# A change to a kernel

A Trainium2 kernel in raw Bass. Each change is traced through the code before it is run; then its result is given, and at the end why.

## The inputs

From the reference program:

~~~python
kernel_name = 'mk_decoder_postln_d1_seqx_r8_2a3434'
~~~

The reference program's inputs, by name, type and shape:

~~~text
x: float32 [4, 256, 256]
ctx_2048: float32 [4, 512, 256]
mask_BxS2_bk0: bool [4, 512]
L0_attn_Wq: float32 [2048, 256]
L0_attn_Wk: float32 [2048, 256]
L0_attn_Wv: float32 [2048, 256]
L0_attn_Wg: float32 [2048, 256]
L0_attn_Wo: float32 [256, 2048]
L0_attn_Ws1: float32 [16, 256]
L0_attn_Ws2: float32 [1024, 16]
L0_attn_bs2: float32 [1024]
L0_attn_g_norm_weight: float32 [128]
L0_ffn_router_weight: float32 [256]
L0_ffn_router_bias: float32 [1]
L0_ffn_w1: float32 [256, 1024]
L0_ffn_b1: float32 [1024]
L0_ffn_w2: float32 [1024, 256]
L0_ffn_b2: float32 [256]
~~~

## The kernel

This version passes the check below. Parts that the changes do not touch are left out, as marked.

~~~python
import numpy as np
import concourse.bass as bass
from concourse import mybir
from contextlib import ExitStack
F32 = mybir.dt.float32
F32R = mybir.dt.float32r
U8 = mybir.dt.uint8
I32 = mybir.dt.int32
ALU = mybir.AluOpType
ACT = mybir.ActivationFunctionType
AX = mybir.AxisListType.X
B, T, D = 4, 256, 256
H, DK, M, R = 16, 128, 64, 16
S2 = 512
DFF = 1024
P = 128
KT = D // P
TT = T // P
PAIRS = H // 2
UNITS = PAIRS * B
MT = S2 // P
FT = DFF // P
CLAMP = 32.0
EPS = 1e-5
NEG = -1e30
C_COS, C_SIN, C_TRI, C_ID, C_ONES, C_ONECOL, C_HALF, C_END = 0, 256, 512, 640, 768, 896, 897, 905
V_GN, V_B1, V_RW, V_RB, V_B2, V_END = 0, 1, 9, 265, 266, 522
W_QK, W_S, W_END = 1024, KT * 1024, KT * 1024 + 128
def decoder_layer(nc, x_tok, x_feat, w_pairs, wo_pairs, ws1, consts, vectors, ctx_feat, ctx_tok,
                  mask, w1, w2, out):
    ctx = ExitStack()
    with ctx:
        def sb(name, shape, dt=F32):
            return ctx.enter_context(nc.sbuf_tensor(name, shape, dt))
        def sem(name):
            return ctx.enter_context(nc.semaphore(name))
# ... lines 37 to 118 left out
        ps = ctx.enter_context(nc.psum_tensor("ps", [P, 8, 512], F32))
# ... lines 120 to 132 left out
        pe_q, pe_k, pe_s, pe_vg, pe_est, pe_c, pe_a, pe_p, pe_qet, pe_w2, pe_o, pe_ogt, pe_wo = (
            sem("pe_" + n) for n in ("q", "k", "s", "vg", "est", "c", "a", "p", "qet", "w2", "o", "ogt", "wo"))
        ac_swq, ac_swk, ac_at, ac_ogh, ac_es, ac_exp, ac_val, ac_qet, ac_th, ac_est, ac_wt, ac_sq = (
            sem("ac_" + n) for n in ("swq", "swk", "at", "ogh", "es", "exp", "val", "qet", "th", "est", "wt", "sq"))
# ... lines 137 to 139 left out
        ve_sum, ve_gate, ve_enz, ve_wt, ve_acc = (sem("ve_" + n) for n in ("sum", "gate", "enz", "wt", "acc"))
# ... lines 141 to 162 left out
        def after(eng, semaphore, count):
            if not isinstance(count, int) or count > 0:
                eng.wait_ge(semaphore, count)
        def over_main(eng, step):
            step(0, 0, 0)
            with eng.Fori(0, PAIRS - 1) as i:
                for b in range(1, B):
                    step(4 * i + b, i, b)
                step(4 * i + 4, i + 1, 0)
            for b in range(1, B):
                step(4 * (PAIRS - 1) + b, PAIRS - 1, b)
        SCORE_BANK, H_BANK = (1, 0), (3, 7, 2, 6)
        OUT_PARTS = [(b, slice(0, TT)) for b in range(B - 1)] + [(B - 1, slice(tt, tt + 1)) for tt in range(TT)]
        def is_last(u):
            return isinstance(u, int) and u == UNITS - 1
        def is_first(u):
            return isinstance(u, int) and u == 0
        def has_next_pair(p):
            return not (isinstance(p, int) and p == PAIRS - 1)
        with nc.Block() as block:
            @block.sync
# ... lines 184 to 214 left out
            def _(pe):
                def passes(o, pairs, first=True, last=True):
                    ops = [x for (ah, al, bh, bl) in pairs for x in ((ah, bh), (ah, bl), (al, bh))]
                    for n, (a, b) in enumerate(ops):
                        mm = pe.matmul(o, a, b, start=first and n == 0, stop=last and n == len(ops) - 1)
                    return mm
                def project_qk(n, p, b):
# ... lines 222 to 250 left out
                def slots(n, p, b):
                    after(pe, ve_sc, n)
                    if b == 0:
                        pe.wait_ge(w_s, p + 1)
                    for tt in range(TT):
                        t = slice((b * TT + tt) * P, (b * TT + tt + 1) * P)
                        mm = pe.matmul(ps_s[:, tt * P:(tt + 1) * P], s1[:, t], ws2[:, :], start=True, stop=True)
                    mm.then_inc(pe_s, 1)
# ... lines 259 to 273 left out
                def scores(u):
                    pe.wait_ge(po_qr, u + 1)
                    pe.wait_ge(po_kr, u + 1)
                    after(pe, ve_wt, 2 * u)
                    for h in range(2):
                        a = h * T
                        pe.matmul(ps_aw[:, h, 0:T], kr[:, a:a + P], qr[:, a:a + T], start=True, stop=True)
                        pe.matmul(ps_aw[:, h, T:T + P], kr[:, a + P:a + T], qr[:, a + P:a + T], start=True, stop=True).then_inc(pe_a, 1)
                def slot_scores(u):
                    pe.wait_ge(ve_at, 2 * u + 2)
                    after(pe, ac_qet, u)
                    for h in range(2):
                        m = slice(h * M, (h + 1) * M)
                        pe.matmul(ps_p[:, h * M:(h + 1) * M], at[:, h, 0:P], es[:, 0, m], start=True, stop=True)
                        pe.matmul(ps_p[:, (2 + h) * M:(3 + h) * M], at[:, h, P:T], es[:, 0, m], start=True, stop=False)
                        mm = pe.matmul(ps_p[:, (2 + h) * M:(3 + h) * M], at[:, h, T:T + P], es[:, 1, m], start=False, stop=True)
                    mm.then_inc(pe_p, 1)
                def turn_probs(u):
                    pe.wait_ge(po_qe, u + 1)
                    for tt in range(TT):
                        mm = pe.transpose(ps_qet[:, tt * P:(tt + 1) * P], qe[:, tt, :], ident)
                    mm.then_inc(pe_qet, 1)
                def token_weights(u, b):
                    pe.wait_ge(ac_qet, u + 1)
                    pe.wait_ge(ac_est, u + 1)
                    if not is_last(u):
                        pe.wait_ge(ve_sc, u + 2)
                    for h in range(2):
                        m = slice(h * M, (h + 1) * M)
                        e = esT[m, b % 2, :]
                        pe.matmul(ps_aw[:, h, 0:T], e[:, 0:P], qeT[m, 0:T], start=True, stop=True)
                        pe.matmul(ps_aw[:, h, T:T + P], e[:, P:T], qeT[m, P:T], start=True, stop=True).then_inc(pe_w2, 1)
# ... lines 306 to 318 left out
                def turn_outputs(u):
                    pe.wait_ge(ve_og, u + 1)
                    if is_last(u):
                        pe.wait_ge(ac_est, u + 1)
                    else:
                        pe.wait_ge(ac_est, u + 2)
                    for g in range(4):
                        mm = pe.transpose(ps_ogt[:, g * P:(g + 1) * P], og[:, g, :], ident)
                    mm.then_inc(pe_ogt, 1)
                def project_out(u, p, b):
# ... lines 329 to 332 left out
                    if not is_last(u):
                        if isinstance(u, int) and u == UNITS - 2:
                            pe.wait_ge(ac_val, u + 2)
                            pe.wait_ge(ac_th, u + 2)
# ... lines 337 to 347 left out
                def slot_inner(c):
                    bank, t = S1_CHUNKS[c]
                    passes(ps[:, bank, 0:t.stop - t.start], [(ws1h[:, k, :], ws1l[:, k, :], xh[:, k, t], xl[:, k, t]) for k in range(KT)]).then_inc(s1_mm, 1)
# ... lines 351 to 367 left out
                def turn_x1(b):
                    pe.wait_ge(t_x1, b + 1)
                    if b == 0:
                        pe.wait_ge(ve_qcos, UNITS)
                    else:
                        pe.wait_ge(t_prob, TT * b)
                    for tt in range(TT):
                        for k in range(KT):
                            mm = pe.transpose(ps[:, 0, (tt * KT + k) * P:(tt * KT + k + 1) * P], acc[:, b * TT + tt, k * P:(k + 1) * P], ident)
                    mm.then_inc(t_x1T, 1)
                def memory_scores(b, tt):
                    pe.wait_ge(t_x1Ts, b + 1)
                    if b == 0 and tt == 0:
                        pe.wait_ge(ve_enz, UNITS)
                        pe.wait_ge(mask_ok, 1)
                    if b > 0:
                        pe.wait_ge(t_prob, TT * b)
                    o = ps[:, SCORE_BANK[tt], :]
                    pe.matmul(o, one_r[:, :], mneg[:, b, :], start=True, stop=False)
                    for k in range(KT):
                        mm = pe.matmul(o, x1T[:, tt, k, :], ctxf[:, b, k, :], start=False, stop=(k == KT - 1))
                    mm.then_inc(t_sc, 1)
                def turn_memory(b):
# ... lines 391 to 393 left out
                    for tt in range(TT):
                        pe.wait_ge(t_prob, TT * b + tt + 1)
                        if b > 0 and tt == 0:
                            pe.wait_ge(t_gelu, FT * (b - 1) + 2)
                        if b == 1 and tt == 1:
                            pe.wait_ge(ve_acc, UNITS)
                        if b > 1 and tt == 1:
                            pe.wait_ge(t_x3, b - 1)
                        for m in range(MT):
                            mm = pe.transpose(ps[:, 3 + tt, m * P:(m + 1) * P], prob[:, tt, m * P:(m + 1) * P], ident)
                        mm.then_inc(t_pT, 1)
                def readout(b):
                    for tt in range(TT):
                        pe.wait_ge(t_pTs[tt], b + 1)
                        if tt == 0:
                            after(pe, t_x2p, b)
                        for m in range(MT):
                            mm = pe.matmul(ps[:, 5, tt * D:(tt + 1) * D], probT[:, tt, m, :], ctxt[:, b, m, :], start=(m == 0), stop=(m == MT - 1))
                    mm.then_inc(t_r, 1)
                def turn_x2(b):
                    pe.wait_ge(t_x2, b + 1)
                    for k in range(KT):
                        for tt in range(TT):
                            mm = pe.transpose(ps[:, 6, (k * TT + tt) * P:(k * TT + tt + 1) * P], acc[:, b * TT + tt, k * P:(k + 1) * P], ident)
                    mm.then_inc(t_x2T, 1)
# ... lines 419 to 431 left out
                def down(b, tt, tiles=range(FT)):
                    bank = 5 if b == B - 1 and tt == 0 else 4
                    if bank == 5:
                        pe.wait_ge(t_x2p, B)
                    elif b == B - 1:
                        pe.wait_ge(t_x3, B - 1)
                    for f in tiles:
                        pe.wait_ge(t_gelu, FT * b + f + 1)
                        mm = pe.matmul(ps[:, bank, tt * D:(tt + 1) * D], hT[:, f, tt * P:(tt + 1) * P], w2s[:, f, :], start=(f == 0), stop=(f == FT - 1))
                    if tiles[-1] == FT - 1 and (tt == TT - 1 or b == B - 1):
                        mm.then_inc(t_y, 1)
                def step(u, p, b):
                    nb = (b + 1) % B
                    np_ = p + 1 if b == B - 1 and has_next_pair(p) else p
                    scores(u)
                    if is_last(u):
                        memory_scores(0, 0)
                    else:
                        project_qk(u + 1, np_, nb)
                    slot_scores(u)
                    if not is_first(u):
# ... lines 453 to 455 left out
                    else:
                        if is_first(u):
                            pe.wait_ge(s1_ok, 2)
                        slots(u + 1, np_, nb)
                        project_vg(u + 1, np_, nb)
                    turn_probs(u)
                    if not is_last(u):
                        slot_sums(u + 1)
                    token_weights(u, b)
                    if not is_first(u):
                        project_out(u - 1, p - 1 if b == 0 else p, (b - 1) % B)
                    if b == 2 and not has_next_pair(p):
                        turn_x1(0)
                    outputs(u, b)
# ... lines 470 to 473 left out
                turn_outputs(UNITS - 1)
                memory_scores(1, 0)
                memory_scores(1, 1)
                turn_x2(0)
                project_out(UNITS - 1, PAIRS - 1, B - 1)
                for b in range(B - 1):
                    hidden(b)
                    turn_memory(b + 1)
                    if b + 2 < B:
                        turn_x1(b + 2)
                    readout(b + 1)
                    down(b, 0)
                    if b + 2 < B:
                        down(b, 1)
                        turn_x2(b + 1)
                        memory_scores(b + 2, 0)
                        memory_scores(b + 2, 1)
                    else:
                        down(b, 1, range(FT // 2))
                        turn_x2(b + 1)
                        down(b, 1, range(FT // 2, FT))
                hidden(B - 1)
                down(B - 1, 0)
                down(B - 1, 1)
            @block.scalar
            def _(act):
                def copy(o, i):
                    return act.activation(o, i, ACT.Copy)
                def swap(n, src, dst, done, ready, used):
                    act.wait_ge(ready, n + 1)
                    after(act, used, n)
                    copy(dst[0:64, :], src[64:128, :])
                    copy(dst[64:128, :], src[0:64, :]).then_inc(done, 1)
                def exp_slots(n):
                    act.wait_ge(ve_sc, n + 1)
                    after(act, pe_p, n)
                    act.activation(es[:, :, :], sc[:, :].rearrange("p (a m) -> p a m", a=TT), ACT.Exp).then_inc(ac_es, 1)
                    after(act, pe_c, n)
                    act.wait_ge(ac_es, n + 1)
                    copy(esh[:, :, :], es[:, :, :]).then_inc(ac_esh, 1)
                def values(n, b):
                    act.wait_ge(pe_vg, n + 1)
                    after(act, pe_o, n - 1)
                    copy(val[:, b % 2, :, :], ps_vg[:, :, 0:256]).then_inc(ac_val, 1)
                def tanh_gate(n):
                    act.wait_ge(pe_vg, n + 1)
                    after(act, ve_gate, n)
                    act.activation(th[:, :, :], ps_vg[:, :, 256:512], ACT.Tanh, scale=0.5).then_inc(ac_th, 1)
                def slots_turned(n, b):
                    act.wait_ge(pe_est, n + 1)
                    after(act, pe_w2, n - 1)
                    copy(esT[:, b % 2, :], ps_est).then_inc(ac_est, 1)
                def off_diagonal(u, dst, ready, used, done):
                    after(act, used, u)
                    for h in range(2):
                        act.wait_ge(ready, 2 * u + h + 1)
                        copy(dst[:, h, P:T], ps_aw[:, h, P:T]).then_inc(done, 1)
                def square(u):
                    act.wait_ge(pe_o, u + 1)
                    after(act, ve_ss, u)
                    act.activation(sq[:, :, :], ps_o.rearrange("p (a d) -> p a d", a=4), ACT.Square).then_inc(ac_sq, 1)
                def outputs_turned(u):
                    act.wait_ge(pe_ogt, u + 1)
                    after(act, pe_wo, u)
                    copy(ogh[:, :, :], ps_ogt.rearrange("p (a d) -> p a d", a=4)).then_inc(ac_ogh, 1)
                def split_qk(p):
                    act.wait_ge(ld_w, 16 * p + 16)
                    after(act, pe_k, 4 * p)
                    copy(wh[:, :, 0:512], raw_tiles[:, :, 0:512]).then_inc(w_hi, 1)
                def split_vg(p):
                    after(act, pe_vg, 4 * p)
                    copy(wh[:, :, 512:1024], raw_tiles[:, :, 512:1024]).then_inc(wv_hi, 1)
                    after(act, pe_s, 4 * p)
                    copy(ws2[:, :], wraw[:, W_S:W_END]).then_inc(ws_hi, 1)
                def split_wo(p):
                    act.wait_ge(ld_wo, 16 * p + 16)
                    after(act, pe_wo, 4 * p)
                    act.activation(woh[:, :, :], woraw[:, :, :], ACT.Copy, scale=gn[:, 0:1]).then_inc(wo_hi, 1)
                def inner_full(c):
                    bank, t = S1_CHUNKS[c]
                    act.wait_ge(s1_mm, c + 1)
                    act.activation(s1_raw[:, t], ps[:, bank, 0:t.stop - t.start], ACT.Identity,
                                   bias=con[:, C_ONECOL:C_ONECOL + 1]).then_inc(s1_full, 1)
                split_qk(0)
                act.wait_ge(ld_ws1, 16)
                copy(ws1h, ws1_raw).then_inc(ws1_hi, 1)
                act.wait_ge(ld_wv0, 32)
                split_vg(0)
                act.wait_ge(ld_xr, 16)
                copy(xh[:, :, T:B * T], xraw[:, :, T:B * T]).then_inc(x_hi, 1)
                swap(0, ps_q, swq, ac_swq, pe_q, ve_qsin)
                act.wait_ge(ld_con, 16)
                inner_full(0)
                act.wait_ge(s1_full, 1)
                copy(s1[:, 0:T], s1_raw[:, 0:T]).then_inc(s1_cp, 1)
                swap(0, ps_k, swk, ac_swk, ve_kcos, po_ksin)
                values(0, 0)
                tanh_gate(0)
                exp_slots(0)
                slots_turned(0, 0)
                inner_full(1)
                inner_full(2)
                act.wait_ge(s1_full, 3)
                copy(s1[:, T:B * T], s1_raw[:, T:B * T]).then_inc(s1_cp, 1)
                def exp_memory(b, tt):
                    act.wait_ge(t_nmax, TT * b + tt + 1)
                    if b > 0:
                        act.wait_ge(t_pT, TT * (b - 1) + tt + 1)
                    act.activation(prob[:, tt, :], ps[:, SCORE_BANK[tt], :], ACT.Exp, bias=nmax[:, b, tt:tt + 1],
                                   scale=float(D) ** -0.5, accum_out=psums[:, b, tt:tt + 1]).then_inc(t_prob, 1)
                def memory_turned(b):
                    act.wait_ge(t_pT, TT * b + 2)
                    after(act, t_r, b)
                    copy(probT[:, 1, :, :], ps[:, 4, :].rearrange("p (m t) -> p m t", m=MT)).then_inc(t_pTs[1], 1)
                def x2_turned(b):
                    act.wait_ge(t_x2T, b + 1)
                    act.wait_ge(pe_vg, UNITS)
                    copy(xh[:, :, b * T:(b + 1) * T], ps[:, 6, :].rearrange("p (k t) -> p k t", k=KT)).then_inc(t_x2h, 1)
                def gelu(b):
                    for f in range(FT):
                        act.wait_ge(t_h, (FT * b + f) // 2 + 1)
                        if f == 0:
                            after(act, t_y, b)
                        act.activation(hT[:, f, :], ps[:, H_BANK[f // 2], (f % 2) * T:(f % 2 + 1) * T], ACT.Gelu_apprx_tanh,
                                       bias=vec[:, V_B1 + f:V_B1 + f + 1]).then_inc(t_gelu, 1)
                def router(b):
                    act.wait_ge(t_rz, b + 1)
                    act.activation(rt[:, b, :], rz[:, b, :], ACT.Tanh, bias=halfrb[:, 0:1], scale=0.5).then_inc(t_rt, 1)
                def step(u, p, b):
                    nb = (b + 1) % B
                    if not is_first(u):
                        square(u - 1)
                    off_diagonal(u, at, pe_a, pe_p, ac_at)
                    if not is_last(u):
                        swap(u + 1, ps_q, swq, ac_swq, pe_q, ve_qsin)
                        swap(u + 1, ps_k, swk, ac_swk, ve_kcos, po_ksin)
                    if not is_first(u):
                        outputs_turned(u - 1)
                    act.wait_ge(po_okm, u + 1)
                    after(act, po_qe, u)
                    after(act, ve_sum, u)
                    act.activation(ee[:, :], okm[:, :], ACT.Exp, scale=float(DK) ** -0.5).then_inc(ac_exp, 1)
                    if not is_last(u):
                        exp_slots(u + 1)
                        values(u + 1, nb)
                    act.wait_ge(pe_qet, u + 1)
                    after(act, pe_w2, 2 * u)
                    copy(qeT[:, :], ps_qet).then_inc(ac_qet, 1)
                    if is_last(u):
                        exp_memory(0, 0)
                    else:
                        tanh_gate(u + 1)
                        slots_turned(u + 1, nb)
                    if b == 2 and has_next_pair(p):
                        split_qk(p + 1)
                    off_diagonal(u, wt, pe_w2, pe_o, ac_wt)
                    if is_last(u):
                        exp_memory(0, 1)
                    if b == 2 and has_next_pair(p):
                        split_vg(p + 1)
                    if b == 0:
                        if is_first(u):
                            act.wait_ge(gn_ok, 1)
                        split_wo(p)
                    if b == 2 and not has_next_pair(p):
                        act.wait_ge(ld_tail, 64)
                        act.wait_ge(pe_k, UNITS)
                        copy(w1h[:, :, 0:512], w1raw[:, :, 0:512]).then_inc(w1_hi, 1)
                        act.wait_ge(pe_vg, UNITS)
                        copy(w1h[:, :, 512:1024], w1raw[:, :, 512:1024]).then_inc(w1_hi, 1)
                over_main(act, step)
                square(UNITS - 1)
                memory_turned(0)
                outputs_turned(UNITS - 1)
                exp_memory(1, 0)
                x2_turned(0)
                exp_memory(1, 1)
                for b in range(B - 1):
                    gelu(b)
                    memory_turned(b + 1)
                    router(b)
                    x2_turned(b + 1)
                    if b + 2 < B:
                        exp_memory(b + 2, 0)
                        exp_memory(b + 2, 1)
                gelu(B - 1)
                router(B - 1)
            @block.vector
            def _(ve):
                tri2 = tri.unsqueeze(1).broadcast_to([P, 2, P])
                cos2 = cos.unsqueeze(1).broadcast_to([P, 2, T])
                sin2 = sin.unsqueeze(1).broadcast_to([P, 2, T])
                def heads(a):
                    return a.rearrange("p (h t) -> p h t", h=2)
                def groups(a, n=4):
                    return a.rearrange("p (g m) -> p g m", g=n)
                def diag(a):
                    return a.rearrange("p (c t) -> p c t", c=3)[:, 0:3:2, :]
                def times_cos(n, src, dst, ready, used, done):
                    ve.wait_ge(ready, n + 1)
                    after(ve, used, n)
                    ve.tensor_tensor(heads(dst[:, :]), heads(src), cos2, ALU.mult).then_inc(done, 1)
                def q_times_sin(n):
                    ve.wait_ge(ac_swq, n + 1)
                    after(ve, po_qr, n)
                    ve.tensor_tensor(heads(qsin[:, :]), heads(swq[:, :]), sin2, ALU.mult).then_inc(ve_qsin, 1)
                def causal(u, dst, ready, used, done):
                    after(ve, used, u)
                    for h in range(2):
                        ve.wait_ge(ready, 2 * u + h + 1)
                        ve.tensor_tensor(diag(dst[:, h, :]), diag(ps_aw[:, h, :]), tri2, ALU.mult).then_inc(done, 1)
                def clip(n):
                    ve.wait_ge(pe_s, n + 1)
                    after(ve, ac_es, n)
                    ve.tensor_scalar(sc[:, :], ps_s, CLAMP, -CLAMP, ALU.min, ALU.max).then_inc(ve_sc, 1)
                def low_es(n):
                    ve.wait_ge(ac_esh, n + 1)
                    after(ve, pe_c, n)
                    ve.tensor_tensor(esl[:, :, :], es[:, :, :], esh[:, :, :].bitcast(F32), ALU.subtract).then_inc(ve_esl, 1)
                def gates(n, b):
                    ve.wait_ge(ac_th, n + 1)
                    ve.scalar_tensor_tensor(out=gate[:, b % 2, :, :], in0=th[:, :, :], scalar=1.0,
                                            in1=ps_vg[:, :, 256:512], op0=ALU.add, op1=ALU.mult).then_inc(ve_gate, 1)
                def inverse_sums(n):
                    ve.wait_ge(pe_c, n + 1)
                    after(ve, po_qe, n)
                    ve.reciprocal(enz[:, :], ps_c).then_inc(ve_enz, 1)
                def mean_square(u):
                    ve.wait_ge(ac_sq, u + 1)
                    after(ve, ve_ze, u)
                    ve.tensor_reduce(ss[:, :], sq[:, :, :], AX, ALU.add).then_inc(ve_ss, 1)
                    ve.wait_ge(ve_sum, u + 1)
                    ve.scalar_tensor_tensor(out=zs[:, :], in0=sume[:, :], scalar=EPS, in1=sume[:, :],
                                            op0=ALU.mult, op1=ALU.mult).then_inc(ve_zs, 1)
                    ve.wait_ge(ve_ss, u + 1)
                    ve.wait_ge(ve_zs, u + 1)
                    after(ve, po_rstd, u)
                    ve.scalar_tensor_tensor(out=ze[:, :], in0=ss[:, :], scalar=1.0 / DK, in1=zs[:, :],
                                            op0=ALU.mult, op1=ALU.add).then_inc(ve_ze, 1)
                def gated(u, b):
                    ve.wait_ge(po_rstd, u + 1)
                    ve.wait_ge(ve_gate, u + 1)
                    after(ve, pe_ogt, u)
                    for g in range(4):
                        mm = ve.scalar_tensor_tensor(
                            out=og[:, g, :], in0=ps_o[:, g * P:(g + 1) * P], scalar=rstd[:, g:g + 1],
                            in1=gate[:, b % 2, g // 2, (g % 2) * DK:(g % 2 + 1) * DK], op0=ALU.mult, op1=ALU.mult)
                    mm.then_inc(ve_og, 1)
                def low_outputs(u):
                    ve.wait_ge(ac_ogh, u + 1)
                    after(ve, pe_wo, u)
                    ve.tensor_tensor(ogl[:, :, :], ps_ogt.rearrange("p (a d) -> p a d", a=4), ogh[:, :, :].bitcast(F32), ALU.subtract).then_inc(ve_ogl, 1)
                def accumulate(u, b):
                    src = ps[:, 4, :] if is_last(u) else ps_wo
                    ve.wait_ge(pe_wo, u + 1)
                    after(ve, ve_acc, u)
                    a = acc[:, b * TT:(b + 1) * TT, :]
                    ve.tensor_tensor(a, src.rearrange("p (a d) -> p a d", a=TT), a, ALU.add).then_inc(ve_acc, 1)
                def low_qk(p):
                    ve.wait_ge(w_hi, p + 1)
                    ve.tensor_tensor(wl[:, :, 0:512], raw_tiles[:, :, 0:512],
                                     wh[:, :, 0:512].bitcast(F32), ALU.subtract).then_inc(w_qk, 1)
                def low_ws2(p):
                    ve.wait_ge(ws_hi, p + 1)
                    ve.tensor_tensor(ws2[64:128, :], wraw[64:128, W_S:W_END], ws2[64:128, :].bitcast(F32), ALU.subtract).then_inc(w_s, 1)
                def low_wo(p):
                    ve.wait_ge(wo_hi, p + 1)
                    ve.scalar_tensor_tensor(out=wol[:, :, :], in0=woraw[:, :, :], scalar=gn[:, 0:1], in1=woh[:, :, :].bitcast(F32),
                                            op0=ALU.mult, op1=ALU.subtract).then_inc(w_wo, 1)
                def low_inner(t, n):
                    ve.wait_ge(s1_cp, n)
                    for q in (32, 96):
                        ins = ve.tensor_tensor(s1[q:q + 32, t], s1_raw[q:q + 32, t], s1[q:q + 32, t].bitcast(F32), ALU.subtract)
                    ins.then_inc(s1_ok, 1)
                def low_x(t):
                    ve.tensor_tensor(xl[:, :, t], xraw[:, :, t], xh[:, :, t].bitcast(F32), ALU.subtract).then_inc(x_ok, 1)
                ve.wait_ge(ld_xf, 16)
                ve.tensor_copy(xh[:, :, 0:T], xraw[:, :, 0:T]).then_inc(x0_hi, 1)
                ve.wait_ge(x0_hi, 1)
                low_x(slice(0, T))
                low_qk(0)
                ve.wait_ge(ws1_hi, 1)
                ve.tensor_tensor(ws1l, ws1_raw, ws1h.bitcast(F32), ALU.subtract).then_inc(ws1_ok, 1)
                low_ws2(0)
                m8 = mrow[:, :, :].bitcast(U8)
                ve.wait_ge(ld_mask, 16)
                ve.tensor_reduce(mval[:, :], m8, AX, ALU.max).then_inc(mval_ok, 1)
                ve.tensor_scalar(mneg[:, :, :], m8, -NEG, NEG, ALU.mult, ALU.add)
                ve.wait_ge(ld_con, 16)
                ve.tensor_copy(one_r[:, :], ones[0:1, :]).then_inc(mask_ok, 1)
# ... lines 764 to 766 left out
                times_cos(0, ps_k, kcos, pe_k, po_kr, ve_kcos)
                low_inner(slice(0, T), 1)
                q_times_sin(0)
                ve.wait_ge(pe_valid, 1)
                ve.tensor_copy(valid[:, :], ps[:, 7, 0:B]).then_inc(valid_ok, 1)
                clip(0)
                ve.wait_ge(x_hi, 1)
                low_x(slice(T, B * T))
                low_es(0)
                gates(0, 0)
                inverse_sums(0)
                ve.wait_ge(ld_vec, 16)
                ve.tensor_scalar(halfrb[:, :], vec[:, V_RB:V_RB + 1], 0.5, None, ALU.mult)
                ve.tensor_scalar(gn[:, :], vec[:, V_GN:V_GN + 1], 0.5, None, ALU.mult).then_inc(gn_ok, 1)
                ve.wait_ge(ld_xt, 16)
                ve.wait_ge(gn_ok, 1)
                def moments(b, eps, bn, st, mean, var, s_bn, s_st, s_mean, s_var, n=None, tiles=slice(0, TT)):
                    n = b if n is None else n
                    for tt in range(tiles.start, tiles.stop):
                        ins = ve.bn_stats(bn[:, tt, :], acc[:, b * TT + tt, :])
                    ins.then_inc(s_bn, 1)
                    ve.wait_ge(s_bn, n + 1)
                    ve.tensor_tensor(st[:, 0, tiles], bn[:, tiles, 1], bn[:, tiles, 4], ALU.add)
                    ve.tensor_tensor(st[:, 1, tiles], bn[:, tiles, 1], bn[:, tiles, 4], ALU.subtract)
                    ve.tensor_tensor(st[:, 2, tiles], bn[:, tiles, 2], bn[:, tiles, 5], ALU.add).then_inc(s_st, 1)
                    ve.wait_ge(s_st, n + 1)
                    ve.tensor_scalar(mean[:, b, tiles], st[:, 0, tiles], 0.5, None, ALU.mult)
                    ve.scalar_tensor_tensor(out=st[:, 3, tiles], in0=st[:, 1, tiles], scalar=0.25, in1=st[:, 1, tiles], op0=ALU.mult, op1=ALU.mult)
                    ve.tensor_scalar(st[:, 4, tiles], st[:, 2, tiles], 1.0 / D, eps, ALU.mult, ALU.add).then_inc(s_mean, 1)
                    ve.wait_ge(s_mean, n + 1)
                    ve.tensor_tensor(var[:, b, tiles], st[:, 3, tiles], st[:, 4, tiles], ALU.add).then_inc(s_var, 1)
                def normalise(b, dst, mean, root, s_root, s_out, n=None, tiles=slice(0, TT)):
                    ve.wait_ge(s_root, (b if n is None else n) + 1)
                    for tt in range(tiles.start, tiles.stop):
                        ins = ve.tensor_scalar(dst(tt), acc[:, b * TT + tt, :], mean[:, b, tt:tt + 1], root[:, b, tt:tt + 1], ALU.subtract, ALU.mult)
                    ins.then_inc(s_out, 1)
                def in_place(b):
                    return lambda tt: acc[:, b * TT + tt, :]
                def moments_x1(b):
                    ve.wait_ge(ve_acc, UNITS - B + b + 1)
                    moments(b, EPS, bn1, st1, mean1, var1, t_bn1, t_st1, t_mean1, t_var1)
                def norm_x1(b):
                    normalise(b, in_place(b), mean1, root1, t_root1, t_x1)
                def x1_turned(b):
                    ve.wait_ge(t_x1T, b + 1)
                    after(ve, t_sc, TT * b)
                    ve.tensor_copy(x1T[:, :, :, :], ps[:, 0, :].rearrange("p (a k t) -> p a k t", a=TT, k=KT)).then_inc(t_x1Ts, 1)
                def max_memory(b, tt):
                    ve.wait_ge(t_sc, TT * b + tt + 1)
                    ve.tensor_reduce(smax[:, b, tt:tt + 1], ps[:, SCORE_BANK[tt], :], AX, ALU.max).then_inc(t_max, 1)
                    ve.wait_ge(t_max, TT * b + tt + 1)
                    ve.tensor_scalar(nmax[:, b, tt:tt + 1], smax[:, b, tt:tt + 1], -float(D) ** -0.5, None, ALU.mult).then_inc(t_nmax, 1)
                def memory_turned(b):
                    ve.wait_ge(t_pT, TT * b + 1)
                    after(ve, t_r, b)
                    ve.tensor_copy(probT[:, 0, :, :], ps[:, 3, :].rearrange("p (m t) -> p m t", m=MT)).then_inc(t_pTs[0], 1)
                    ve.wait_ge(t_prob, TT * b + TT)
                    ve.reciprocal(pinv[:, b, :], psums[:, b, :]).then_inc(t_pinv, 1)
                    ve.wait_ge(t_pinv, b + 1)
                    ve.tensor_scalar(pval[:, b, :], pinv[:, b, :], valid[:, b:b + 1], None, ALU.mult).then_inc(t_pval, 1)
                def add_memory(b):
                    ve.wait_ge(t_r, b + 1)
                    ve.wait_ge(t_pval, b + 1)
                    for tt in range(TT):
                        ins = ve.scalar_tensor_tensor(out=acc[:, b * TT + tt, :], in0=ps[:, 5, tt * D:(tt + 1) * D], scalar=pval[:, b, tt:tt + 1],
                                                      in1=acc[:, b * TT + tt, :], op0=ALU.mult, op1=ALU.add)
                    ins.then_inc(t_x2p, 1)
                    ve.wait_ge(t_x2p, b + 1)
                    moments(b, EPS, bn2, st2, mean2, var2, t_bn2, t_st2, t_mean2, t_var2)
                def norm_x2(b):
                    normalise(b, in_place(b), mean2, root2, t_root2, t_x2)
                def router(b):
                    ve.wait_ge(t_x2, b + 1)
                    ve.tensor_tensor(rprod[:, :, :], acc[:, b * TT:(b + 1) * TT, :], vec[:, V_RW:V_RW + D].unsqueeze(1).broadcast_to([P, TT, D]), ALU.mult).then_inc(t_rprod, 1)
                    ve.wait_ge(t_rprod, b + 1)
                    ve.tensor_reduce(rz[:, b, :], rprod[:, :, :], AX, ALU.add).then_inc(t_rz, 1)
                def low_x2(b):
                    ve.wait_ge(t_x2h, b + 1)
                    batch = slice(b * T, (b + 1) * T)
                    ve.tensor_tensor(xl[:, :, batch], ps[:, 6, :].rearrange("p (k t) -> p k t", k=KT), xh[:, :, batch].bitcast(F32),
                                     ALU.subtract).then_inc(t_x2l, 1)
                def router_weight(b):
                    ve.wait_ge(t_rt, b + 1)
                    ve.tensor_scalar(rw[:, b, :], rt[:, b, :], 0.25, 0.25, ALU.mult, ALU.add).then_inc(t_rw, 1)
                    ve.wait_ge(t_rw, b + 1)
                    ve.wait_ge(t_x2l, b + 1)
                    for tt in range(TT):
                        a = acc[:, b * TT + tt, :]
                        ins = ve.scalar_tensor_tensor(out=a, in0=vec[:, V_B2:V_B2 + D], scalar=rw[:, b, tt:tt + 1], in1=a, op0=ALU.mult, op1=ALU.add)
                    ins.then_inc(t_yb, 1)
                def add_ffn(n):
                    b, tiles = OUT_PARTS[n]
                    ve.wait_ge(t_y, n + 1)
                    ve.wait_ge(t_yb, b + 1)
                    for tt in range(tiles.start, tiles.stop):
                        bank, a = 5 if b == B - 1 and tt == 0 else 4, acc[:, b * TT + tt, :]
                        ins = ve.scalar_tensor_tensor(out=a, in0=ps[:, bank, tt * D:(tt + 1) * D], scalar=rw[:, b, tt:tt + 1], in1=a, op0=ALU.mult, op1=ALU.add)
                    ins.then_inc(t_x3, 1)
                def moments_x3(n):
                    b, tiles = OUT_PARTS[n]
                    ve.wait_ge(t_x3, n + 1)
                    moments(b, EPS / 4, bn3, st3, mean3, var3, t_bn3, t_st3, t_mean3, t_var3, n, tiles)
                def norm_out(n):
                    b, tiles = OUT_PARTS[n]
                    normalise(b, lambda tt: res[:, b, tt, :], mean3, root3, t_root3, t_out, n, tiles)
                def step(u, p, b):
                    nb = (b + 1) % B
                    if not is_first(u):
                        mean_square(u - 1)
                    causal(u, at, ac_at, pe_p, ve_at)
                    if is_first(u):
                        low_inner(slice(T, B * T), 2)
                    if not is_first(u):
                        gated(u - 1, (b - 1) % B)
                    if not is_last(u):
                        times_cos(u + 1, ps_q, qcos, ac_swq, po_qr, ve_qcos)
                        times_cos(u + 1, ps_k, kcos, pe_k, po_kr, ve_kcos)
                    ve.wait_ge(pe_p, u + 1)
                    ve.wait_ge(ve_enz, u + 1)
                    after(ve, po_okm, u)
                    ve.tensor_tensor(ok[:, :], ps_p, enz[:, :], ALU.mult).then_inc(ve_ok, 1)
                    ve.wait_ge(ve_ok, u + 1)
                    ve.tensor_reduce(mx[:, :], groups(ok[:, :]), AX, ALU.max).then_inc(ve_mx, 1)
                    if not is_last(u):
                        clip(u + 1)
                    if not is_first(u):
                        low_outputs(u - 1)
                    if not is_last(u):
                        q_times_sin(u + 1)
                        low_es(u + 1)
                    if b >= 2 and not has_next_pair(p):
                        moments_x1(b - 2)
                    ve.wait_ge(ac_exp, u + 1)
                    after(ve, ve_zs, u)
                    ve.tensor_reduce(sume[:, :], groups(ee[:, :]), AX, ALU.add).then_inc(ve_sum, 1)
                    if is_last(u):
                        max_memory(0, 0)
                    else:
                        gates(u + 1, nb)
                    if b >= 2 and not has_next_pair(p):
                        norm_x1(b - 2)
                    causal(u, wt, ac_wt, pe_o, ve_wt)
                    if b == 2 and not has_next_pair(p):
                        x1_turned(0)
                    if not is_last(u):
                        inverse_sums(u + 1)
                    else:
                        max_memory(0, 1)
                    if b == 2 and has_next_pair(p):
                        low_qk(p + 1)
                        low_ws2(p + 1)
                    if not is_first(u):
                        accumulate(u - 1, (b - 1) % B)
                    if b == 0:
                        low_wo(p)
                over_main(ve, step)
                memory_turned(0)
                mean_square(UNITS - 1)
                x1_turned(1)
                gated(UNITS - 1, B - 1)
                add_memory(0)
                low_outputs(UNITS - 1)
                norm_x2(0)
                max_memory(1, 0)
                low_x2(0)
                max_memory(1, 1)
                moments_x1(2)
                norm_x1(2)
                accumulate(UNITS - 1, B - 1)
                router(0)
                for b in range(B - 1):
                    memory_turned(b + 1)
                    if b + 2 < B:
                        x1_turned(b + 2)
                    if b == 0:
                        moments_x1(3)
                        norm_x1(3)
                    add_memory(b + 1)
                    router_weight(b)
                    norm_x2(b + 1)
                    router(b + 1)
                    if b + 2 < B:
                        add_ffn(b)
                        low_x2(b + 1)
                        moments_x3(b)
                        max_memory(b + 2, 0)
                        norm_out(b)
                        max_memory(b + 2, 1)
                    else:
                        low_x2(b + 1)
                        add_ffn(b)
                        moments_x3(b)
                        norm_out(b)
                router_weight(B - 1)
                for n in range(B - 1, len(OUT_PARTS)):
                    add_ffn(n)
                    moments_x3(n)
                    norm_out(n)
            @block.gpsimd
            def _(po):
                sin2 = sin.unsqueeze(1).broadcast_to([P, 2, T])
                def rotate(n):
                    po.wait_ge(ac_swk, n + 1)
                    after(po, po_kr, n)
                    po.tensor_tensor(ksin[:, :].rearrange("p (h t) -> p h t", h=2), swk[:, :].rearrange("p (h t) -> p h t", h=2), sin2, ALU.mult).then_inc(po_ksin, 1)
                    po.wait_ge(ve_qcos, n + 1)
                    po.wait_ge(ve_qsin, n + 1)
                    after(po, pe_a, n)
                    po.tensor_tensor(qr[:, :], qcos[:, :], qsin[:, :], ALU.add).then_inc(po_qr, 1)
                    po.wait_ge(ve_kcos, n + 1)
                    po.wait_ge(po_ksin, n + 1)
                    po.tensor_tensor(kr[:, :], kcos[:, :], ksin[:, :], ALU.add).then_inc(po_kr, 1)
                def inverse_root(u):
                    po.wait_ge(ve_ze, u + 1)
                    after(po, ve_og, u)
                    po.tensor_tensor(rstd[:, :], ze[:, :], con[:, C_HALF:C_HALF + 4], ALU.pow).then_inc(po_rstd, 1)
                def low_vg(p):
                    po.wait_ge(wv_hi, p + 1)
                    po.tensor_tensor(wl[:, :, 512:1024], raw_tiles[:, :, 512:1024],
                                     wh[:, :, 512:1024].bitcast(F32), ALU.subtract).then_inc(w_vg, 1)
                low_vg(0)
                po.wait_ge(ld_con, 16)
                rotate(0)
                def step(u, p, b):
                    if not is_first(u):
                        inverse_root(u - 1)
                    po.wait_ge(ve_mx, u + 1)
                    after(po, ac_exp, u)
                    po.tensor_tensor(okm[:, :].rearrange("p (g m) -> p g m", g=4), ok[:, :].rearrange("p (g m) -> p g m", g=4),
                                     mx[:, :].unsqueeze(2).broadcast_to([P, 4, M]), ALU.subtract).then_inc(po_okm, 1)
                    po.wait_ge(ac_exp, u + 1)
                    after(po, pe_qet, u)
                    po.tensor_tensor(qe[:, :, :], ee[:, :].rearrange("p (a m) -> p a m", a=TT),
                                     enz[:, :].rearrange("p (a m) -> p a m", a=TT), ALU.mult).then_inc(po_qe, 1)
                    if b >= 2 and not has_next_pair(p):
                        root(b - 2, var1, root1, t_var1, t_root1)
                    if not is_last(u):
                        rotate(u + 1)
                    if b == 2 and has_next_pair(p):
                        low_vg(p + 1)
                    if b >= 2 and not has_next_pair(p):
                        low_w1(b - 2)
                def low_w1(half):
                    c = slice(half * 512, (half + 1) * 512)
                    po.wait_ge(w1_hi, half + 1)
                    po.tensor_tensor(w1l[:, :, c], w1raw[:, :, c], w1h[:, :, c].bitcast(F32), ALU.subtract).then_inc(w1_ok, 1)
                def root(b, var, out_root, ready, done, n=None, tiles=slice(0, TT)):
                    po.wait_ge(ready, (b if n is None else n) + 1)
                    po.tensor_tensor(out_root[:, b, tiles], var[:, b, tiles], con[:, C_HALF:C_HALF + TT][:, tiles], ALU.pow).then_inc(done, 1)
                over_main(po, step)
                inverse_root(UNITS - 1)
                root(0, var2, root2, t_var2, t_root2)
                root(2, var1, root1, t_var1, t_root1)
                root(3, var1, root1, t_var1, t_root1)
                for b in range(B - 1):
                    root(b + 1, var2, root2, t_var2, t_root2)
                    root(b, var3, root3, t_var3, t_root3)
                for n in range(B - 1, len(OUT_PARTS)):
                    b, tiles = OUT_PARTS[n]
                    root(b, var3, root3, t_var3, t_root3, n, tiles)
def _constants():
    inv_freq = (np.float32(1.0) / np.float32(10000.0) ** (np.arange(0, DK, 2, dtype=np.float32) / np.float32(DK))).astype(np.float32)
    ang = (inv_freq[:, None] * np.arange(T, dtype=np.float32)[None, :]).astype(np.float32).astype(np.float64)
    con = np.zeros((P, C_END), np.float32)
    con[:, C_COS:C_COS + T] = np.concatenate([np.cos(ang), np.cos(ang)], 0)
    con[:, C_SIN:C_SIN + T] = np.concatenate([-np.sin(ang), np.sin(ang)], 0)
    con[:, C_TRI:C_TRI + P] = np.triu(np.ones((P, P)))
    con[:, C_ID:C_ID + P] = np.eye(P)
    con[:, C_ONES:C_ONES + P] = 1.0
    con[R::32, C_ONECOL] = 1.0
    con[:, C_HALF:C_HALF + 8] = -0.5
    return con
def kernel(x, ctx_2048, mask_BxS2_bk0, L0_attn_Wq, L0_attn_Wk, L0_attn_Wv, L0_attn_Wg, L0_attn_Wo, L0_attn_Ws1,
           L0_attn_Ws2, L0_attn_bs2, L0_attn_g_norm_weight, L0_ffn_router_weight, L0_ffn_router_bias, L0_ffn_w1,
           L0_ffn_b1, L0_ffn_w2, L0_ffn_b2):
    import concourse.bacc as bacc
    from concourse.bass_utils import run_bass_kernel_spmd
    f32 = np.float32
    x, c = np.asarray(x), np.asarray(ctx_2048)
    def by_partition(a, tiles):
        return a.reshape(tiles, P, -1).transpose(1, 0, 2)
    w = [np.asarray(a).reshape(PAIRS, 2 * DK, KT, P).transpose(0, 3, 2, 1) for a in (L0_attn_Wq, L0_attn_Wk, L0_attn_Wv, L0_attn_Wg)]
    w = np.concatenate(w, 3).reshape(PAIRS, P, KT * 1024)
    stack = np.zeros((PAIRS, 4, 32, 2 * M), f32)
    stack[:, :, 0:R] = np.asarray(L0_attn_Ws2).reshape(PAIRS, 1, 2 * M, R).transpose(0, 1, 3, 2)
# ... lines 1052 to 1078 left out
    aps = [nc.dram_tensor(n, a.shape, mybir.dt.from_np(a.dtype), kind="ExternalInput").ap() for n, a in arrays.items()]
    out = nc.dram_tensor("out", (P, B, TT, D), F32, kind="ExternalOutput").ap()
# ... lines 1081 to 1084 left out
~~~

## The check

Each version is built for the chip and then run in the instruction-level simulator with its race detector on. The run must end, and the outputs must be finite and agree with the reference within bounds. A version can fail by a data race, a semaphore race, a deadlock, NaN or inf, wrong values, a read of memory that it has not written, or a refusal by the build. The simulator fills memory that was never written with NaN and refuses most reads of bytes that still belong to an earlier tile.

## Change 1, to the kernel above

~~~diff
--- before.py
+++ after.py
@@ -606,6 +606,8 @@
                     off_diagonal(u, at, pe_a, pe_p, ac_at)
                     if not is_last(u):
                         swap(u + 1, ps_q, swq, ac_swq, pe_q, ve_qsin)
+                        if b == 2 and has_next_pair(p):
+                            split_qk(p + 1)
                         swap(u + 1, ps_k, swk, ac_swk, ve_kcos, po_ksin)
                     if not is_first(u):
                         outputs_turned(u - 1)
@@ -615,17 +617,15 @@
                     act.activation(ee[:, :], okm[:, :], ACT.Exp, scale=float(DK) ** -0.5).then_inc(ac_exp, 1)
                     if not is_last(u):
                         exp_slots(u + 1)
-                        values(u + 1, nb)
                     act.wait_ge(pe_qet, u + 1)
                     after(act, pe_w2, 2 * u)
                     copy(qeT[:, :], ps_qet).then_inc(ac_qet, 1)
                     if is_last(u):
                         exp_memory(0, 0)
                     else:
+                        values(u + 1, nb)
                         tanh_gate(u + 1)
                         slots_turned(u + 1, nb)
-                    if b == 2 and has_next_pair(p):
-                        split_qk(p + 1)
                     off_diagonal(u, wt, pe_w2, pe_o, ac_wt)
                     if is_last(u):
                         exp_memory(0, 1)
@@ -899,6 +899,8 @@
                     ve.wait_ge(ac_exp, u + 1)
                     after(ve, ve_zs, u)
                     ve.tensor_reduce(sume[:, :], groups(ee[:, :]), AX, ALU.add).then_inc(ve_sum, 1)
+                    if b == 2 and has_next_pair(p):
+                        low_qk(p + 1)
                     if is_last(u):
                         max_memory(0, 0)
                     else:
@@ -913,7 +915,6 @@
                     else:
                         max_memory(0, 1)
                     if b == 2 and has_next_pair(p):
-                        low_qk(p + 1)
                         low_ws2(p + 1)
                     if not is_first(u):
                         accumulate(u - 1, (b - 1) % B)
~~~

### Trace

1. The hunks:
 - ACT `step`: `split_qk(p + 1)` moves from after `slots_turned` to between the two swaps. It touches `raw_tiles`, `wh[:, :, 0:512]`, `ld_w`, `pe_k`, `w_hi`.
 - ACT `step`: `values(u + 1, nb)` moves from after `exp_slots` to before `tanh_gate`. It touches `ps_vg`, `val`, `pe_vg`, `pe_o`, `ac_val`.
 - VE `step`: `low_qk(p + 1)` moves from before `low_ws2` to before `gates`. It touches `wl[:, :, 0:512]`, `w_hi`, `w_qk`.

2. `split_qk(p + 1)` runs at u = 4p+2. It waits `ld_w >= 16p+32` and `pe_k >= 4p+4`. With one `pe_k` increment per unit, count 4p+4 belongs to unit 4p+3, which PE issues as `project_qk(u + 1, ...)` in this same step. For p=0 that is count 4 at u=2; for p=3, 16 at u=14; for p=6, 28 at u=26. Could ACT block PE here? The k swap that follows waits `ve_kcos >= u+2`, and `times_cos(u + 1, ps_k, ...)` waits `pe_k >= u+2`. The old order needed the same count at nearly the same place, so `pe_k` adds no new dependency.

3. Could unit 4p+3's q matmuls still read `wh`? `swap(u + 1, ps_q, ...)`, now directly ahead, waits `pe_q >= u+2`; `split_qk` then waits for `pe_k`. Both projections are complete whichever is issued first, so the overwrite is ordered. `project_qk` is partly left out.

4. Could VE be needed for the q or k projection while ACT holds it up? VE's `causal(u, at, ...)` uses `ac_at`, produced before the q swap. Its q `times_cos` uses `ac_swq`, also produced before `split_qk`. Its k `times_cos` needs only `pe_k` and an old `po_kr`. No printed edge returns to `w_hi` before ACT reaches it.

5. The load for pair p+1 is in the omitted sync lines. Printed consumers of pair p's raw data (`low_qk(p)`, `low_ws2(p)`, `low_vg(p)`) run at step 4p−2, or in the prologue for p=0, four units before the new wait. No printed consumer needed to free `wraw` has moved behind the wait. `split_vg(p + 1)` has no load wait of its own but still follows `split_qk(p + 1)` on ACT, after the `ld_w` wait.

6. `low_qk(p + 1)` waits `w_hi >= p+2`. On ACT that increment now precedes the `ac_exp` activation of step u. VE reaches `low_qk` after `ve.wait_ge(ac_exp, u + 1)`, so the producer is already behind it. The `wl` overwrite inherits the `pe_k` and `pe_q` waits through `w_hi`. `w_qk` rises earlier, only after both halves hold pair p+1, and the next q/k projection is unit 4p+4. `low_ws2` keeps its own `ws_hi` wait; `ws_hi` comes from the unmoved `split_vg`, and `low_ws2` writes separate storage.

7. `values(u + 1, nb)` waits `pe_vg >= u+2` and, by `after(act, pe_o, n - 1)`, `pe_o >= u`. ACT now first waits `pe_qet >= u+1`. Can PE need `ac_val = u+2` before `turn_probs(u)`? PE order is `slots(u + 1)`, `project_vg(u + 1)`, `turn_probs(u)`. `turn_probs` waits only `po_qe`, which needs `ac_exp(u)`, issued on ACT before either position. Overwriting `ps_vg` for unit u+1 concerns `ac_val = u+1`, made in the previous step. No cycle appears. `pe_o = u` comes from `outputs(u - 1)`, a step earlier.

8. Which orders relied on `ac_qet(u)` or `ac_esh(u+1)` following `values(u+1)`? `token_weights` uses `ac_qet` before writing `ps_aw`; it does not touch `val`. `project_out` may reuse gate/value banks: for UNITS−2 it names `ac_val` and `ac_th` explicitly, count 32, both produced at step 30. Its general branch and `slot_sums` are partly left out. Waits on `ac_th`, `ve_gate` or a later `ac_est` still imply `values`, since the PSUM page of the Trainium skill gives ScalarE and VectorE strict FIFO queues.

9. Could `gates` now read the `ps_vg` banks against ACT? It waits `ac_th >= u+2`. `tanh_gate(u + 1)` still follows `values(u + 1)` on ACT, so both ACT reads end before VE's. `val[:, b % 2]` alternates, and `pe_o >= u` frees its previous use. `outputs(u)` needs unit u's values, made in step u−1.

10. Edges: the moved split sits inside `not is_last(u)`, true for every b=2. At u=30 `values(31)` runs; at u=31 neither old nor new code calls it. The last pair skips split and low parts. Prologue counts stay intact: `w_hi` ends at 8, `ac_val` at 32.

11. The riskiest new access is the early overwrite of `wh[:, :, 0:512]`, closed by `after(act, pe_k, 4 * p)` behind the q swap's `pe_q` wait. The residual doubt is an omitted `project_out` branch that leaned on `ac_qet`. The forecast is a pass.

Verdict before the run: it passes the check (chance of passing: 88 in 100).

### Result

The version passed the check.

## Why change 1 passed

A near version failed with a data race:

~~~text
PsumBankConflict: PSUM bank conflict (core 0): DVE READ(ps) and the earlier Activation READ(ps) both use PSUM bank 2, partitions 0-31, and nothing orders them: the earlier instruction is Activation instruction #31 and engine DVE is only synchronized with Activation instructions through #30.
Prior Instruction I-1682 : ACT Activation wait:S[pe_vg]>=2 out=[dt.float32@val_set+512:[[1024, 128], [1, 512]]] in=[dt.float32@ps_set+1024:[[4096, 128], [512, 2], [1, 256]], 0, 1, 0] func=ActivationFunctionType.Copy  update:S[ac_val]++1
[cut]
~~~

From that version to this one:

~~~diff
--- before.py
+++ after.py
@@ -624,6 +624,6 @@
                         exp_memory(0, 0)
                     else:
+                        values(u + 1, nb)
                         tanh_gate(u + 1)
-                        values(u + 1, nb)
                         slots_turned(u + 1, nb)
                     off_diagonal(u, wt, pe_w2, pe_o, ac_wt)
~~~

The easiest break was in ACT's `else:` branch, where `values(u + 1, nb)` moved down beside `tanh_gate(u + 1)`. Both read `ps_vg`. VE's `gates` reads `ps_vg[:, :, 256:512]` after only `ve.wait_ge(ac_th, n + 1)`, and it has no wait on `ac_val`. The order is kept by `values(u + 1, nb)` standing ahead of `tanh_gate(u + 1)`. ScalarE is strict FIFO, so the `ac_th` increment also covers the earlier copy.

The near version put `values` after `tanh_gate`. Its message shows the ACT Copy with `S[pe_vg]>=2` and `S[ac_val]++1`, writing `val_set+512`, which is `values(1, 1)`. That is Activation instruction #31, and DVE is ordered only through #30, likely the Tanh. The DVE read is not named; it is likely `gates(1, 1)`. The columns differ, but both reads use bank 2.

The deciding rule is stated by both the message and the PSUM page of the Trainium skill: two engines' unordered accesses to one bank and quadrant conflict, even when both are reads. The `split_qk` and `low_qk` moves hold through `after(act, pe_k, 4 * p)` and `ve.wait_ge(w_hi, p + 1)`.

On a chip. No chip run of this version is shown, and a pass in the simulator leaves that open.

The trace in hindsight. Step 9 decided it: it asked whether `gates` could meet ACT in the `ps_vg` banks, and closed that with `values` before `tanh_gate` on ACT. The near version's message confirms exactly that dependence. One premise is false: step 8 asks about `ac_esh(u+1)` following `values(u+1)`, but `exp_slots(u + 1)`, which raises `ac_esh`, stands ahead of `values(u + 1, nb)` in both versions, so of these two only `ac_qet(u)` changed its place against it. The conclusion of step 8 does not depend on this.

Step 11 ranked the `wh` overwrite as the riskiest access; the near run shows that the bank shared with `gates` was at least as fragile. Steps 3, 5, 7 and 8 rested partly on left-out lines (`project_qk`, the sync loads, `outputs`, `project_out`, `slot_sums`). The pass settles for the simulator the doubt that a hidden `project_out` branch leaned on `ac_qet`.

To carry over. When ScalarE reads of one PSUM bank and quadrant are reordered, check which of them carries the semaphore that VectorE's read there waits on: it must be the last, unless VectorE's read and the later ones are ordered, either way round, in another way, such as a wait on their semaphore too, even if all the accesses are reads of different columns.
